# Four-layer decoder stack mixing attention, state-space and expert feed-forward blocks

A Trainium2 kernel in Tile, and a series of changes to it. Each change is traced through the code, then its result is given.

The kernel keeps 2048 tokens in SBUF as four groups of four 128-token tiles and runs each layer over them in place in `self.x[g]`. In the first two attention layers `prologue` projects a group's queries, keys and values, and `staggered` then walks the 16 tiles: `maxima16` (in `l0_attn` alone) and `scores16` on TensorE, `exponentials16` with its `Exp` on ScalarE, and `combine16`, a generator advanced in four parts, for values, normalisation and output projection. PSUM is split into four one-bank `b1` slots and two two-bank `b2` slots, while SBUF tiles such as `kbm` (one slot) and `v32` (six slots) rotate by tag. Semaphores follow from the tracked accesses, slots of one tag are granted in code order, and matmuls issued directly one after another through `pinned` keep their written order.

## The inputs

The reference program's inputs, by name, type and shape:

~~~text
x: float32 [16, 128, 256]
ctx_768: float32 [16, 128, 192]
L0_attn_Wq: float32 [256, 256]
L0_attn_bq: float32 [256]
L0_attn_Wk: float32 [256, 256]
L0_attn_bk: float32 [256]
L0_attn_Wv: float32 [256, 256]
L0_attn_bv: float32 [256]
L0_attn_Wo: float32 [256, 256]
L0_attn_bo: float32 [256]
L0_xattn_Wq: float32 [256, 256]
L0_xattn_bq: float32 [256]
L0_xattn_Wk: float32 [192, 256]
L0_xattn_bk: float32 [256]
L0_xattn_Wv: float32 [192, 256]
L0_xattn_bv: float32 [256]
L0_xattn_Wo: float32 [256, 256]
L0_xattn_bo: float32 [256]
L0_xattn_ln_gamma: float32 [256]
L0_xattn_ln_beta: float32 [256]
L0_ffn_Wr: float32 [256, 32]
L0_ffn_br: float32 [32]
L0_ffn_Wg_s: float32 [256, 128]
L0_ffn_bg_s: float32 [128]
L0_ffn_Wu_s: float32 [256, 128]
L0_ffn_bu_s: float32 [128]
L0_ffn_Wd_s: float32 [128, 256]
L0_ffn_bd_s: float32 [256]
L0_ffn_Wg: float32 [32, 256, 128]
L0_ffn_bg: float32 [32, 128]
L0_ffn_Wu: float32 [32, 256, 128]
L0_ffn_bu: float32 [32, 128]
L0_ffn_Wd: float32 [32, 128, 256]
L0_ffn_bd: float32 [32, 256]
L1_attn_W_q: float32 [256, 256]
L1_attn_W_k: float32 [256, 256]
L1_attn_W_v: float32 [256, 256]
L1_attn_W_o: float32 [256, 256]
L1_attn_centers: float32 [16, 64, 16]
L1_attn_log_scales: float32 [16, 64]
L1_attn_amplitudes: float32 [16, 64]
L1_xattn_Wq: float32 [256, 1024]
L1_xattn_Wk: float32 [192, 1024]
L1_xattn_Wv: float32 [192, 1024]
L1_xattn_Wo: float32 [1024, 256]
L1_xattn_bo: float32 [256]
L1_ffn_w_gate: float32 [1024, 256]
L1_ffn_w_up: float32 [1024, 256]
L1_ffn_w_down: float32 [256, 1024]
L2_attn_norm_w: float32 [256]
L2_attn_out_w_blk: float32 [256, 512]
L2_attn_out_b_blk: float32 [256]
L2_attn_f_in_w: float32 [1288, 256]
L2_attn_f_conv_w: float32 [768, 4]
L2_attn_f_conv_b: float32 [768]
L2_attn_f_dt_bias: float32 [8]
L2_attn_f_A_log: float32 [8]
L2_attn_f_D: float32 [8]
L2_attn_f_gnorm_w: float32 [512]
L2_attn_f_out_w: float32 [256, 512]
L2_attn_b_in_w: float32 [1288, 256]
L2_attn_b_conv_w: float32 [768, 4]
L2_attn_b_conv_b: float32 [768]
L2_attn_b_dt_bias: float32 [8]
L2_attn_b_A_log: float32 [8]
L2_attn_b_D: float32 [8]
L2_attn_b_gnorm_w: float32 [512]
L2_attn_b_out_w: float32 [256, 512]
L2_xattn_Wq: float32 [256, 512]
L2_xattn_Wk: float32 [192, 512]
L2_xattn_Wv: float32 [192, 512]
L2_xattn_Wout: float32 [512, 256]
L2_xattn_bout: float32 [256]
L2_ffn_Wg: float32 [256, 8]
L2_ffn_W1: float32 [8, 256, 512]
L2_ffn_W2: float32 [8, 512, 256]
L3_attn_proj_w: float32 [256, 256]
L3_attn_proj_b: float32 [256]
L3_attn_wq: float32 [16, 16, 16]
L3_attn_wk: float32 [16, 16, 16]
L3_xattn_Wq: float32 [256, 512]
L3_xattn_Wk: float32 [192, 512]
L3_xattn_Wv: float32 [192, 512]
L3_xattn_Wo: float32 [512, 256]
L3_xattn_bo: float32 [256]
L3_ffn_W_fc: float32 [1024, 256]
L3_ffn_b_fc: float32 [1024]
L3_ffn_A_fc: float32 [16, 256]
L3_ffn_B_fc: float32 [1024, 16]
L3_ffn_W_proj: float32 [256, 1024]
L3_ffn_b_proj: float32 [256]
L3_ffn_A_proj: float32 [16, 1024]
L3_ffn_B_proj: float32 [256, 16]
~~~

## The kernel

This version passes the check below. Parts that the changes do not touch are left out, as marked.

~~~python
from contextlib import ExitStack
import concourse.bass as bass
import concourse.tile as tile
from concourse import bass_isa, mybir
from concourse.masks import make_identity
from concourse._compat import with_exitstack
F = mybir.dt.float32
BF = mybir.dt.bfloat16
U32 = mybir.dt.uint32
AF = mybir.ActivationFunctionType
ALU = mybir.AluOpType
AX = mybir.AxisListType
PSUM = bass.MemoryType.PSUM
P = 128
B = 16
T = B * P
DM = 256
DC = 192
NG = 4
GB = B // NG
GT = GB * P
EPS = 1e-5
MAGIC = 12582912.0
NEG = -1.0e30
class Decoder:
    def __init__(self, ctx, tc, a, out):
        self.tc, self.nc, self.a, self.out = tc, tc.nc, a, out
        nc = self.nc
        pool = lambda name, bufs, **k: ctx.enter_context(tc.tile_pool(name=name, bufs=bufs, **k))
# ... lines 30 to 38 left out
        for g in range(NG):
            xt = const.tile([P, GB, DM], F, tag=f"x{g}", name=f"x{g}")
            nc.sync.dma_start(out=xt, in_=xv[g])
            self.x.append(xt)
        self.col = const.tile([P, a["cols"].shape[1]], F, tag="cols", name="cols")
        nc.sync.dma_start(out=self.col, in_=a["cols"])
        self.ident = const.tile([P, P], F, tag="ident", name="ident")
        make_identity(nc, self.ident)
        self.identb = const.tile([P, P], BF, tag="identb", name="identb")
        nc.vector.tensor_copy(self.identb, self.ident)
        self.ones = const.tile([P, P], F, tag="ones", name="ones")
        nc.gpsimd.memset(self.ones, 1.0)
        self.eps = const.tile([P, 1], F, tag="eps", name="eps")
        nc.gpsimd.memset(self.eps, EPS)
        self.tri = {}
        for name, step, mult in (("up", 1, -1), ("low", -1, 1)):
            t = const.tile([P, P], F, tag=f"tri_{name}", name=f"tri_{name}")
# ... lines 56 to 59 left out
        self.hmask = const.tile([P, 8], F, tag="hmask", name="hmask")
# ... lines 61 to 66 left out
        self.par = const.tile([P, 2], F, tag="par", name="par")
        nc.vector.tensor_reduce(self.par, self.hmask.rearrange("p (h two) -> p two h", two=2), AX.X, ALU.add)
        self.bc = const.tile([P, a["bcast"].shape[1]], F, tag="bcast", name="bcast")
        nc.sync.dma_start(out=self.bc, in_=a["bcast"].to_broadcast([P, a["bcast"].shape[1]]))
        self.ctx0 = const.tile([P, T], F, tag="ctx0", name="ctx0")
        self.ctx1 = const.tile([DC - P, T], F, tag="ctx1", name="ctx1")
    def open_psum(self):
        self.psum = ExitStack()
        self.ps = self.psum.enter_context(self.tc.tile_pool(name="psum", bufs=1, space=PSUM))
    def close_psum(self):
        self.psum.close()
    def b1(self, name="b1"):
        return self.ps.tile([P, 512], F, tag="b1", name=name, bufs=4)
    def b2(self, name="b2"):
        return self.ps.tile([P, 1024], F, tag="b2", name=name, bufs=2)
    def small(self, shape, name, dt=F, bufs=None):
        return self.sm.tile(shape, dt, tag=f"{name}_{'x'.join(map(str, shape))}", name=name, bufs=bufs)
    def evac(self, out, in_):
        self.flip ^= 1
        if self.flip:
            self.nc.vector.tensor_copy(out, in_)
        else:
            self.nc.scalar.copy(out, in_)
    def slot(self, shape, name):
        return self.wp.tile(shape, F, tag="w8", name=name, bufs=7)
    def load_into(self, dst, key):
        src = self.a[key]
        rows = src.shape[0]
        full = rows // P
        self.nc.sync.dma_start(out=dst[:, 0:full, :], in_=src[0 : full * P, :].rearrange("(c p) n -> p c n", p=P))
        if rows % P:
            self.nc.sync.dma_start(out=dst[0 : rows % P, full, :], in_=src[full * P : rows, :])
    def load(self, key, chunks=None):
        rows, n = self.a[key].shape
        w = self.slot([P, -(-rows // P), n], key)
        self.load_into(w, key)
        return w
    def load4(self, keys):
        w = self.slot([P, len(keys), 2, DM], keys[0])
        for i, key in enumerate(keys):
            self.load_into(w[:, i], key)
        return [w[:, i] for i in range(len(keys))]
    def row(self, key):
        r = self.wp.tile([1, DM], F, tag="row", name=key, bufs=6)
        self.nc.sync.dma_start(out=r, in_=self.a[key])
        return r
    def brow(self, wk, key):
        r = wk.tile([P, DM], F, tag=key, name=key)
        self.nc.sync.dma_start(out=r, in_=self.a[key].to_broadcast([P, DM]))
        return r
    def c(self, name):
        lo, n = COLS[name]
        return self.col[:, lo : lo + n]
    def b(self, name):
        lo, n = BCAST[name]
        return self.bc[:, lo : lo + n]
    def mm(self, out, pairs, bias=None):
        n = len(pairs)
        for i, (lhsT, rhs) in enumerate(pairs):
            self.nc.tensor.matmul(out, lhsT, rhs, start=i == 0, stop=i == n - 1 and bias is None)
        if bias is not None:
            self.nc.tensor.matmul(out, self.ones[0:1, 0 : out.shape[0]], bias, start=False, stop=True)
    def ctx_l(self, w, lo, hi, cols):
        return [(w[:, 0, lo:hi], self.ctx0[:, cols]), (w[0 : DC - P, 1, lo:hi], self.ctx1[:, cols])]
    def ctx_r(self, w, lo, hi, cols):
        return [(self.ctx0[:, cols], w[:, 0, lo:hi]), (self.ctx1[:, cols], w[0 : DC - P, 1, lo:hi])]
    def transpose_group(self, src, dst, width=DM, shift=None):
        for k in range(width // P):
            ps = self.b1("tr")
            for t in range(GB):
                self.nc.tensor.transpose(ps[:, t * P : (t + 1) * P], src[:, t, k * P : (k + 1) * P], self.ident)
            if shift is None:
                self.evac(dst[:, k, :], ps)
            else:
                self.nc.vector.tensor_scalar(dst[:, k, :], ps, shift, None, ALU.add)
    def rsqrt(self, out, in_, scale=1.0):
        self.nc.scalar.activation(out, in_, AF.Sqrt, bias=self.eps[:, 0:1], scale=scale)
        self.nc.vector.reciprocal(out, out)
    def norm_tokens(self, src, dst, engine=None):
        nc = self.nc
        st = self.small([P, GB, 6], "bnst")
        mv = self.small([P, GB, 2], "bnmv")
        rs = self.small([P, GB], "rstd")
        for t in range(GB):
            nc.vector.bn_stats(st[:, t, :], src[:, t, :])
            nc.vector.bn_aggr(mv[:, t, :], st[:, t, :])
        self.rsqrt(rs, mv[:, :, 1])
        for t in range(GB):
            (engine or nc.vector).tensor_scalar(
                dst[:, t, :], src[:, t, :], mv[:, t, 0:1], rs[:, t : t + 1], ALU.subtract, ALU.mult
            )
    def layernorm(self, g, engine=None):
        h = self.hp.tile([P, GB, DM], F, tag="h", name="h", bufs=2)
        self.norm_tokens(self.x[g], h, engine)
        return h
    def hidden_T(self, h, shift=None):
        hT = self.hp.tile([P, 2, GT], F, tag="hT", name="hT", bufs=5)
        self.transpose_group(h, hT, shift=shift)
        return hT
    def add_x(self, g, t, ps):
        self.nc.vector.tensor_tensor(self.x[g][:, t, :], self.x[g][:, t, :], ps, ALU.add)
    def project_out(self, wk, c, wo, bias, done):
        nch = c.shape[1] // P
        cT = wk.tile([P, nch, P], F, tag="cT", name="cT", bufs=2)
        for k0 in range(0, nch, 4):
            k1 = min(nch, k0 + 4)
            ps = self.b1("ctr")
            for k in range(k0, k1):
                self.nc.tensor.transpose(ps[:, (k - k0) * P : (k - k0 + 1) * P], c[:, k * P : (k + 1) * P], self.ident)
            self.evac(cT[:, k0:k1, :].rearrange("p c n -> p (c n)"), ps[:, 0 : (k1 - k0) * P])
        po = self.b1("proj")[:, 0:DM]
        self.mm(po, [(cT[:, k, :], wo[:, k, :]) for k in range(nch)], bias)
        done(po)
    def values16(self, wk, pairs_of, bias):
        nc = self.nc
        v = wk.tile([P, GB, 16, 17], F, tag="v16", name="v16", bufs=2)
        nc.gpsimd.memset(v[:, :, :, 16:17], 1.0)
        for t in range(GB):
            ps = self.b1("v")[:, 0:DM]
            self.mm(ps, pairs_of(t), bias)
            self.evac(v[:, t, :, 0:16], ps.rearrange("p (h d) -> p h d", h=16))
        return v
    def pinned(self, *a, **k):
        self.tc.keep_in_program_order(self.nc.tensor.matmul(*a, **k))
    def pinned_transpose(self, out, in_):
        self.tc.keep_in_program_order(self.nc.tensor.transpose(out, in_, self.ident))
    def values32(self, wk, pairs, bias):
        nc = self.nc
        v = wk.tile([P, 16, 32], F, tag="v32", name="v32", bufs=6)
        nc.gpsimd.memset(v[:, :, 16:32], 0.0)
        nc.gpsimd.memset(v[:, :, 16:17], 1.0)
        ps = self.b1("v")[:, 0:DM]
        self.mm(ps, pairs)
        nc.vector.tensor_tensor(
            v[:, :, 0:16], ps.rearrange("p (h d) -> p h d", h=16), bias.rearrange("p (h d) -> p h d", h=16), ALU.add
        )
        return v
    def maxima16(self, qb, kbm, s):
        nc = self.nc
        nm = self.small([P, 2, 4, 2], "nm", BF)
        tiles = [self.b1("s16") for _ in range(4)]
        for ps in tiles:
            self.pinned(ps, self.identb, self.cmask, start=True, stop=False)
        for half in range(2):
            for r in range(4):
                rows = slice(32 * r, 32 * r + 32)
                self.pinned(
                    tiles[r][:, 256 * half : 256 * half + 256].rearrange("p (a k) -> p a k", a=2),
                    qb[rows, half, s],
                    kbm[rows, half, :, s],
                    start=False,
                    stop=half == 1,
                )
        for r in range(4):
            nc.vector.tensor_reduce(
                nm[:, :, r, :], tiles[r].rearrange("p (h a k) -> p h a k", h=2, a=2), AX.X, ALU.max, negate=True
            )
        return nm
    def scores16(self, qm, kT, s, more):
        tiles = [self.b2("st16").rearrange("p (r h a q) -> p r h a q", r=2, h=2, a=2) for _ in range(2)]
        for half in range(2):
            for r in range(4):
                rows = slice(32 * r, 32 * r + 32)
                self.pinned(
                    tiles[r // 2][:, r % 2, half],
                    kT[rows, half, s],
                    qm[rows, half, :, s],
                    start=half == 0,
                    stop=half == 1 and not more,
                )
        return tiles
    def exponentials16(self, wk, tiles, scale, nm):
        nc = self.nc
        if nm is not None:
            for r in range(4):
                for half in range(2):
                    for i in range(2):
                        self.pinned(
                            tiles[r // 2][:, r % 2, half, i],
                            nm[:, half, r, i : i + 1].to_broadcast([P, P]),
                            self.identb,
                            start=False,
                            stop=half == 1 and i == 1,
                        )
        es = []
        for i, st in enumerate(tiles):
            e = wk.tile([P, 2, 2, 2, P], F, tag=f"e16{i}", name=f"e16{i}", bufs=2)
            nc.scalar.activation(
                e.rearrange("p r h a q -> p (r h a q)"), st.rearrange("p r h a q -> p (r h a q)"), AF.Exp, scale=scale
            )
            if nm is not None:
                flat = e.rearrange("p r h a q -> p (r h a) q")
                nc.gpsimd.affine_select(
                    out=flat, in_=flat, pattern=[[0, 8], [1, P]], compare_op=ALU.is_ge, fill=0.0, base=0, channel_multiplier=-1
                )
            es.append(e)
        return es
    def combine16(self, wk, es, v, wo, done):
        nc = self.nc
        ps = self.b1("o16")
        for k, (half, i) in enumerate(((0, 0), (1, 0), (0, 1), (1, 1))):
            n = 2 * half + i
            for j in range(4):
                self.pinned(
                    ps[32 * j : 32 * j + 32, n * P : (n + 1) * P],
                    v[:, 4 * n + j, :],
                    es[i][:, j // 2, half, j % 2, :],
                    start=k == 0,
                    stop=k == 3,
                )
        o = wk.tile([P, 512], F, tag="oT", name="oT", bufs=2)
        nc.scalar.copy(o, ps)
        yield
        ps = self.b1("o16t")
        for n in range(4):
            self.pinned_transpose(ps[:, n * P : (n + 1) * P], o[:, n * P : (n + 1) * P])
        po = ps.rearrange("p (h d) -> p h d", h=16)
        c = wk.tile([P, DM], F, tag="c", name="c", bufs=2)
        r = self.small([P, 16], "rsum")
        nc.vector.reciprocal(r, po[:, :, 16])
        nc.vector.tensor_tensor(
            c.rearrange("p (h d) -> p h d", h=16), po[:, :, 0:16], r.unsqueeze(2).to_broadcast([P, 16, 16]), ALU.mult
        )
        yield
        ps = self.b1("ctr")[:, 0:DM]
        for k in range(2):
            self.pinned_transpose(ps[:, k * P : (k + 1) * P], c[:, k * P : (k + 1) * P])
        cT = wk.tile([P, DM], F, tag="cT", name="cT", bufs=2)
        nc.vector.tensor_copy(cT, ps)
        yield
        ps = self.b1("proj")[:, 0:DM]
        for k in range(2):
            self.pinned(ps, cT[:, k * P : (k + 1) * P], wo[:, k, :], start=k == 0, stop=k == 1)
        done(ps)
        yield
    def staggered(self, prologue, maxima, scores, exponentials, combine):
        state = {0: prologue(0)}
        nm = maxima(state[0], 0) if maxima else None
        parts = {}
        def part(n):
            if n in parts:
                next(parts[n])
        for n in range(B + 3):
            g, t = divmod(n, GB)
            if n < B:
                st = scores(state[g], t)
            part(n - 3)
            part(n - 2)
            if n < B:
                es = exponentials(state[g], t, st, nm)
                if maxima and n + 1 < B:
                    nm = maxima(state[(n + 1) // GB], (n + 1) % GB)
            if 0 < n <= B:
                parts[n - 1] = combine(state[(n - 1) // GB], (n - 1) // GB, (n - 1) % GB, last)
                part(n - 1)
            last = es
            part(n - 2)
            if t == GB - 2 and g + 1 < NG:
                state[g + 1] = prologue(g + 1)
    def normalize(self, c, po, heads, d, eps=None):
        nc = self.nc
        r = self.small([P, heads], "rsum")
        if eps is None:
            nc.vector.reciprocal(r, po[:, :, d])
        else:
            nc.vector.tensor_scalar(r, po[:, :, d], eps, None, ALU.add)
            nc.vector.reciprocal(r, r)
        nc.vector.tensor_tensor(
            c.rearrange("p (h d) -> p h d", h=heads), po[:, :, 0:d], r.unsqueeze(2).to_broadcast([P, heads, d]), ALU.mult
        )
    def l0_attn(self):
        nc = self.nc
        wq, wk_, wv, wo = self.load4(["L0_attn_Wq", "L0_attn_Wk", "L0_attn_Wv", "L0_attn_Wo"])
        self.nc.sync.dma_start(out=self.ctx0, in_=self.a["ctxT"][0:P, :])
        self.nc.sync.dma_start(out=self.ctx1, in_=self.a["ctxT"][P:DC, :])
        with self.tc.tile_pool(name="l0a", bufs=1) as wk:
            bv, bo = self.brow(wk, "L0_attn_bv"), self.brow(wk, "L0_attn_bo")
            cm = wk.tile([P, 4, P], BF, tag="cmask", name="cmask")
# ... lines 345 to 347 left out
            )
            self.cmask = cm.rearrange("p h k -> p (h k)")
            bqm = wk.tile([P, 2, 2], F, tag="bqm", name="bqm")
            nc.vector.tensor_tensor(
                bqm,
                self.c("L0_attn_bq").unsqueeze(2).to_broadcast([P, 2, 2]),
                self.par.unsqueeze(1).to_broadcast([P, 2, 2]),
                ALU.mult,
            )
            bk = self.c("L0_attn_bk")
            T4 = lambda t: slice(t * P, (t + 1) * P)
            def prologue(g):
                hT = self.hidden_T(self.layernorm(g))
                nc.gpsimd.tensor_tensor(self.x[g], self.x[g], bo.unsqueeze(1).to_broadcast([P, GB, DM]), ALU.add)
                qm = wk.tile([P, 2, 2, GT], F, tag="qm", name="qm", bufs=2)
                qb = wk.tile([P, 2, GT], BF, tag="qb", name="qb", bufs=2)
                kT = wk.tile([P, 2, GT], F, tag="kT", name="kT", bufs=2)
                kbm = wk.tile([P, 2, 2, GT], BF, tag="kbm", name="kbm", bufs=1)
                for half in range(2):
                    cols = slice(half * P, (half + 1) * P)
                    ps = self.b1("qT")
                    self.mm(ps, [(wq[:, k, cols], hT[:, k, :]) for k in range(2)])
                    nc.vector.tensor_scalar(
                        qm[:, half, 0, :], ps, self.c("L0_attn_bq")[:, half : half + 1], self.par[:, 0:1], ALU.add, ALU.mult
                    )
                    nc.scalar.activation(
                        qm[:, half, 1, :], ps, AF.Identity, scale=self.par[:, 1:2], bias=bqm[:, half, 1:2]
                    )
                    nc.gpsimd.tensor_tensor(qb[:, half, :], qm[:, half, 0, :], qm[:, half, 1, :], ALU.add)
                    ps = self.b1("kT")
                    self.mm(ps, [(wk_[:, k, cols], hT[:, k, :]) for k in range(2)])
                    nc.vector.tensor_scalar(kT[:, half, :], ps, bk[:, half : half + 1], None, ALU.add)
                    for i in range(2):
                        nc.gpsimd.tensor_scalar(kbm[:, half, i, :], kT[:, half, :], self.par[:, i : i + 1], None, ALU.mult)
                v = [self.values32(wk, [(hT[:, k, T4(t)], wv[:, k, :]) for k in range(2)], bv) for t in range(GB)]
                return qm, qb, kT, kbm, v
            self.staggered(
                prologue,
                lambda s, t: self.maxima16(s[1], s[3], T4(t)),
                lambda s, t: self.scores16(s[0], s[2], T4(t), True),
                lambda s, t, st, nm: self.exponentials16(wk, st, 0.25, nm),
                lambda s, g, t, es: self.combine16(wk, es, s[4][t], wo, lambda ps: self.add_x(g, t, ps)),
            )
    def l0_xattn(self):
        nc = self.nc
        wq, wk_, wv, wo = self.load4(["L0_xattn_Wq", "L0_xattn_Wk", "L0_xattn_Wv", "L0_xattn_Wo"])
        gamma, beta = self.b("ln_gamma"), self.b("ln_beta")
        T4 = lambda t: slice(t * P, (t + 1) * P)
        def over_length(n, scale):
            nc.vector.tensor_scalar(n, n, 1e-24, None, ALU.max)
            nc.scalar.activation(n, n, AF.Sqrt, scale=scale)
            nc.vector.reciprocal(n, n)
        with self.tc.tile_pool(name="l0x", bufs=1) as wk:
            bq, bv, bo = (self.brow(wk, f"L0_xattn_{n}") for n in ("bq", "bv", "bo"))
            def prologue(g):
                kT = wk.tile([P, 2, GT], F, tag="kT", name="kT", bufs=2)
                sq = self.hp.tile([P, 2, GT], F, tag="hT", name="ksq", bufs=5)
                for half in range(2):
                    ps = self.b1("kT")
                    self.mm(ps, self.ctx_l(wk_, half * P, (half + 1) * P, slice(g * GT, (g + 1) * GT)))
                    nc.vector.tensor_scalar(kT[:, half, :], ps, self.c("L0_xattn_bk")[:, half : half + 1], None, ALU.add)
                    nc.scalar.activation(sq[:, half, :], kT[:, half, :], AF.Square)
                ps = self.b1("ksum")[:, 0:GB]
                for t in range(GB):
                    self.mm(ps[:, t : t + 1], [(sq[:, half, T4(t)], self.ones[:, 0:1]) for half in range(2)])
                rk = self.small([P, GB], "rk")
                nc.vector.tensor_copy(rk, ps)
                over_length(rk, 16.0)
                v = [
                    self.values32(wk, self.ctx_r(wv, 0, DM, slice(g * GT + t * P, g * GT + (t + 1) * P)), bv)
                    for t in range(GB)
                ]
                hT = self.hidden_T(self.layernorm(g))
                qp = wk.tile([P, GB, DM], F, tag="qp", name="qp", bufs=2)
                n = self.small([P, GB], "l2n")
                junk = wk.tile([P, DM], BF, tag="junk", name="junk", bufs=1)
                for t in range(GB):
                    ps = self.b1("qp")[:, 0:DM]
                    self.mm(ps, [(hT[:, k, T4(t)], wq[:, k, :]) for k in range(2)])
                    nc.vector.tensor_tensor(qp[:, t, :], ps, bq, ALU.add)
                    nc.scalar.activation(junk, qp[:, t, :], AF.Square, accum_out=n[:, t : t + 1])
                over_length(n, 1.0)
                u = self.hp.tile([P, GB, DM], F, tag="h", name="unit", bufs=2)
                for t in range(GB):
                    nc.gpsimd.tensor_scalar(u[:, t, :], qp[:, t, :], n[:, t : t + 1], None, ALU.mult)
                qm = wk.tile([P, 2, 2, GT], F, tag="qm", name="qm", bufs=2)
                for half in range(2):
                    ps = self.b1("utr")
                    for t in range(GB):
                        nc.tensor.transpose(ps[:, T4(t)], u[:, t, half * P : (half + 1) * P], self.ident)
                    nc.vector.tensor_scalar(qm[:, half, 0, :], ps, self.par[:, 0:1], None, ALU.mult)
                    nc.scalar.activation(qm[:, half, 1, :], ps, AF.Copy, scale=self.par[:, 1:2])
                nc.gpsimd.tensor_tensor(qp, qp, bo.unsqueeze(1).to_broadcast([P, GB, DM]), ALU.add)
                return qm, kT, rk, v, qp
            def combine(s, g, t, es):
                qp = s[4]
                def done(ps):
                    nc.vector.tensor_tensor(qp[:, t, :], qp[:, t, :], ps, ALU.add)
                    if t == GB - 1:
                        self.norm_tokens(qp, qp)
                        nc.gpsimd.tensor_tensor(qp, qp, gamma.unsqueeze(1).to_broadcast([P, GB, DM]), ALU.mult)
                        nc.gpsimd.tensor_tensor(qp, qp, beta.unsqueeze(1).to_broadcast([P, GB, DM]), ALU.add)
                        nc.gpsimd.tensor_tensor(self.x[g], self.x[g], qp, ALU.add)
                return self.combine16(wk, es, s[3][t], wo, done)
            self.staggered(
                prologue,
                None,
                lambda s, t: self.scores16(s[0], s[1], T4(t), False),
                lambda s, t, st, nm: self.exponentials16(wk, st, s[2][:, t : t + 1], None),
                combine,
            )
    def l0_ffn(self):
        nc = self.nc
        E, K = 32, 8
        wr = self.wp.tile([P, 2, E], F, tag="wr", name="wr")
        self.load_into(wr, "L0_ffn_Wr")
        bd = self.wp.tile([E, DM], F, tag="bd", name="bd")
        nc.sync.dma_start(out=bd, in_=self.a["L0_ffn_bd"])
        bds = self.row("L0_ffn_bd_s")
        def expert(e):
            w = self.slot([P, 3, DM], "expert")
            a = self.a
            gu = [a["L0_ffn_Wg_s"], a["L0_ffn_Wu_s"]] if e < 0 else [a["L0_ffn_Wg"][e], a["L0_ffn_Wu"][e]]
            for i, src in enumerate(gu):
                nc.sync.dma_start(
                    out=w[:, i, :].rearrange("p (c n) -> p c n", c=2), in_=src.rearrange("(c p) n -> p c n", p=P)
                )
            nc.sync.dma_start(out=w[:, 2, :], in_=a["L0_ffn_Wd_s"] if e < 0 else a["L0_ffn_Wd"][e])
            return w
        with self.tc.tile_pool(name="l0f", bufs=1) as wk:
            hTs = []
            w_all = wk.tile([P, B * E + P], F, tag="w_all", name="w_all")
            nc.gpsimd.memset(w_all[:, B * E :], 0.0)
            for g in range(NG):
# ... lines 482 to 486 left out
                aff = wk.tile([P, GB, E], F, tag="aff", name="aff", bufs=2)
# ... lines 488 to 492 left out
                rest = wk.tile([P, GB, E], F, tag="rest", name="rest", bufs=2)
# ... lines 494 to 508 left out
            for g in range(NG):
# ... lines 510 to 513 left out
                wT = wk.tile([E, GT], F, tag="wT", name="wT", bufs=2)
# ... lines 515 to 519 left out
            for e in range(-1, E):
# ... lines 521 to 523 left out
                for g in range(NG):
# ... lines 525 to 527 left out
                    gs = wk.tile([P, GT], F, tag="gs", name="gs", bufs=3)
# ... lines 529 to 540 left out
    def l1_attn(self):
# ... lines 542 to 548 left out
        with self.tc.tile_pool(name="l1a", bufs=1) as wk:
            c2row = wk.tile([1, 2, 512], F, tag="c2row", name="c2row")
            nc2 = wk.tile([P, 8], F, tag="nc2", name="nc2")
            am = wk.tile([P, 8, 2], F, tag="am", name="am")
            with self.tc.tile_pool(name="l1prep", bufs=1) as pp:
# ... lines 554 to 558 left out
                c2 = pp.tile([P, 1024], F, tag="c2", name="c2")
# ... lines 560 to 579 left out
            for g in range(NG):
                hT = self.hidden_T(self.layernorm(g))
                qk, sq = [], []
                for name, w in (("qT", wq), ("kT", wk_)):
                    dst = wk.tile([P, 2, GT], F, tag=name, name=name)
                    d2 = wk.tile([P, 2, GT], F, tag=f"{name}2", name=f"{name}2")
# ... lines 586 to 593 left out
                qa = wk.tile([P, 8, GT], F, tag="qa", name="qa")
# ... lines 595 to 600 left out
                for t in range(GB):
# ... lines 602 to 609 left out
                    ka = wk.tile([P, 1024], F, tag="ka", name="ka", bufs=2)
# ... lines 611 to 618 left out
                    va = wk.tile([P, 272], F, tag="va", name="va", bufs=2)
# ... lines 620 to 628 left out
                    c = wk.tile([P, DM], F, tag="c", name="c", bufs=2)
                    self.normalize(c, po.rearrange("p (h d) -> p h d", h=16), 16, 16, eps=1e-6)
                    self.project_out(wk, c, wo, None, lambda ps: self.add_x(g, t, ps))
    def xattn64(self, H, names, bias, tag):
        nc = self.nc
        NC = H // 2
        wq, wk_, wv, wo = (self.load(n) for n in names)
        bo = self.row(bias)
        with self.tc.tile_pool(name=tag, bufs=1) as wk:
            for g in range(NG):
                gs = slice(g * GT, (g + 1) * GT)
                kT = wk.tile([P, NC, GT], F, tag="kT", name="kT")
# ... lines 641 to 645 left out
                qT = wk.tile([P, NC, GT], F, tag="qT", name="qT")
# ... lines 647 to 650 left out
                for t in range(GB):
                    s = slice(t * P, (t + 1) * P)
                    v = wk.tile([P, H, 65], F, tag="v64", name="v64", bufs=2)
# ... lines 654 to 658 left out
                    c = wk.tile([P, H * 64], F, tag="c", name="c", bufs=2)
# ... lines 660 to 662 left out
    def attend64(self, wk, qT, kT, v, s, n, c):
# ... lines 664 to 678 left out
        e = wk.tile([P, 2, 4, P], F, tag="e64", name="e64", bufs=2)
# ... lines 680 to 686 left out
    def l1_xattn(self):
        self.xattn64(16, [f"L1_xattn_{n}" for n in ("Wq", "Wk", "Wv", "Wo")], "L1_xattn_bo", "l1x")
    def quantized(self, src, out, unit, engine):
        nc = self.nc
        nt = src.shape[1]
        nc.vector.tensor_reduce(unit, src, AX.X, ALU.max, apply_absolute_value=True)
        nc.vector.tensor_scalar(unit, unit, 1e-5, 1.0 / 127.0, ALU.max, ALU.mult)
        q = self.small([P, nt], "qscale")
        nc.vector.reciprocal(q, unit)
        for t in range(nt):
            engine.tensor_scalar(out[:, t, :], src[:, t, :], q[:, t : t + 1], MAGIC, ALU.mult, ALU.add)
    def l1_ffn(self):
        nc = self.nc
        ws = [self.load(f"L1_ffn_{n}") for n in ("w_gate", "w_up", "w_down")]
        with self.tc.tile_pool(name="l1f", bufs=1) as wk:
            mean = wk.tile([P, 3], F, tag="mean", name="mean")
            part = wk.tile([P, 3], F, tag="part", name="part")
            wsc = wk.tile([P, 3], F, tag="wsc", name="wsc")
            shift = wk.tile([P, 1], F, tag="shift", name="shift")
# ... lines 706 to 718 left out
            for i, w in enumerate(ws):
# ... lines 720 to 722 left out
                t = wk.tile(list(w.shape), BF, tag=f"wb{i}", name=f"wb{i}")
# ... lines 724 to 726 left out
            for g in range(NG):
# ... lines 728 to 730 left out
                hT = wk.tile([P, 2, GT], BF, tag="hTb", name="hTb", bufs=2)
# ... lines 732 to 735 left out
                for t in range(GB):
                    y = wk.tile([P, 1, 1024], F, tag="gy", name="gy", bufs=3)
                    for n in range(2):
# ... lines 739 to 745 left out
                        up = wk.tile([P, 512], F, tag="up", name="up", bufs=2)
# ... lines 747 to 751 left out
                    yT = wk.tile([P, 8, P], BF, tag="yT", name="yT", bufs=2)
# ... lines 753 to 764 left out
    def l2_attn(self):
        nc = self.nc
        CH, NH = 768, 8
# ... lines 768 to 777 left out
        with self.tc.tile_pool(name="l2a", bufs=1) as wk:
# ... lines 779 to 782 left out
            pw = wk.tile([P, 2, 4, DM], F, tag="pw", name="pw")
# ... lines 784 to 788 left out
            na = wk.tile([P, 2, NH], F, tag="na", name="na")
# ... lines 790 to 793 left out
            for d, t in (("f", "low"), ("b", "up")):
                after[d] = wk.tile([P, P], F, tag=f"after_{d}", name=f"after_{d}")
                nc.vector.tensor_tensor(after[d], self.tri[t], self.ident, ALU.subtract)
            for g in range(NG):
# ... lines 798 to 800 left out
                junk = wk.tile([P, DM], F, tag="junk", name="junk", bufs=2)
# ... lines 802 to 814 left out
                dt = wk.tile([P, 2, GB, NH], F, tag="dt", name="dt", bufs=2)
                da = wk.tile([P, 2, GB, NH], F, tag="da", name="da", bufs=2)
# ... lines 817 to 843 left out
    def mamba(self, wk, g, i, d, hT, wz, wx, dt, da, upto, after, pw, bias):
        nc = self.nc
        NH = 8
        xs = wk.tile([P, 6, GT], F, tag="xs", name="xs", bufs=1)
        cw, cbias = self.c(f"L2_{d}_conv_w"), self.c(f"L2_{d}_conv_b")
        for ch in range(6):
            ps = self.b1("xBC")
            self.mm(ps, [(wx[:, k, ch * P : (ch + 1) * P], hT[:, k, :]) for k in range(2)])
            xc = wk.tile([P, GB, P + 3], F, tag="xc", name="xc", bufs=2)
# ... lines 853 to 855 left out
            acc = wk.tile([P, GB, P], F, tag="acc", name="acc", bufs=2)
# ... lines 857 to 864 left out
        z = wk.tile([P, GB, 512], F, tag="z", name="z", bufs=1)
# ... lines 866 to 870 left out
        for t in range(GB):
# ... lines 872 to 874 left out
            cbm = wk.tile([P, P], F, tag="cbm", name="cbm", bufs=2)
            nc.vector.tensor_tensor(cbm, ps, upto, ALU.mult)
            rd = wk.tile([P, NH, P], F, tag="rd", name="rd", bufs=1)
# ... lines 878 to 885 left out
            w = wk.tile([P, NH, P], F, tag="w", name="w", bufs=2)
# ... lines 887 to 891 left out
            xt = wk.tile([P, NH, 64], F, tag="xt", name="xt", bufs=2)
            nc.scalar.copy(xt.rearrange("p h d -> p (h d)"), px)
            xd = wk.tile([P, NH, 64], F, tag="xd", name="xd", bufs=2)
# ... lines 895 to 909 left out
    def l2_xattn(self):
        self.xattn64(8, [f"L2_xattn_{n}" for n in ("Wq", "Wk", "Wv", "Wout")], "L2_xattn_bout", "l2x")
    def l2_ffn(self):
        nc = self.nc
        E, CAP = 8, T // 8
        NB = B + E - 1
        I32 = mybir.dt.int32
        wg = self.wp.tile([P, 2, E], F, tag="wg2", name="wg2")
# ... lines 918 to 920 left out
        with self.tc.tile_pool(name="l2f", bufs=1) as wk:
            tile_ = lambda shape, name, dt=F, bufs=1: wk.tile(shape, dt, tag=name, name=name, bufs=bufs)
# ... lines 923 to 992 left out
            def ranks(mask):
                nc.vector.tensor_copy(run[0][:, 8:, :], mask)
                for i, k in enumerate((1, 2, 4, 8)):
                    src, dst = run[i % 2], run[1 - i % 2]
                    nc.vector.tensor_tensor(dst[:, 8:, :], src[:, 8:, :], src[:, 8 - k : 8 + B - k, :], ALU.add)
                ps = self.b1("rank")
                self.mm(ps[:, 0 : B * E], [(upb, flat(mask)), (onesb, flat(run[0][:, 7 : 7 + B, :]))])
                self.mm(ps[:, B * E : (B + 1) * E], [(onesb, run[0][:, 7 + B, :])])
                return ps[:, 0 : B * E].rearrange("p (t e) -> p t e", e=E), ps[:, B * E : (B + 1) * E]
# ... lines 1002 to 1068 left out
            for b in range(NB):
                if b % 4 == 0:
                    k = min(4, NB - b)
                    hb = wk.tile([P, 4, DM], F, tag="hb", name="hb", bufs=2)
# ... lines 1073 to 1088 left out
                hT = wk.tile([P, 2, P], F, tag="hTs", name="hTs", bufs=3)
# ... lines 1090 to 1092 left out
                y = wk.tile([P, 512], F, tag="y", name="y", bufs=2)
# ... lines 1094 to 1097 left out
                yT = wk.tile([P, 4, P], F, tag="yT", name="yT", bufs=2)
# ... lines 1099 to 1101 left out
                yo = wk.tile([P, DM], F, tag="yo", name="yo", bufs=2)
                nc.scalar.copy(yo, po)
                nc.scalar.dma_start(out=ys[b * P : (b + 1) * P, :], in_=yo)
            for t in range(B):
                back = wk.tile([P, DM], F, tag="back", name="back", bufs=4)
# ... lines 1107 to 1111 left out
    def l3_attn(self):
# ... lines 1113 to 1118 left out
        with self.tc.tile_pool(name="l3a", bufs=1) as wk:
            one16 = wk.tile([P, 4], F, tag="one16", name="one16")
# ... lines 1121 to 1123 left out
            slot1 = wk.tile([P, 1], F, tag="slot1", name="slot1")
            nc.vector.tensor_reduce(slot1, one16, AX.X, ALU.add)
            mts = []
            for i in range(2):
                mt = wk.tile([P, GB, P], F, tag=f"mt{i}", name=f"mt{i}")
                nc.gpsimd.memset(mt, 0.0)
                mts.append(mt)
            v = wk.tile([P, B, 16, 32], F, tag="v", name="v")
# ... lines 1132 to 1147 left out
            with self.tc.tile_pool(name="l3ps", bufs=1, space=PSUM) as pp:
                self.l3_units(wk, pp, wqk, pT, v, slot1, mts)
            self.open_psum()
    def l3_units(self, wk, pp, wqk, pT, v, slot1, mts):
        nc = self.nc
        r = lambda j: slice(32 * j, 32 * j + 32)
        one = lambda name: pp.tile([P, 512], F, tag="one", name=name, bufs=3)
        heads = {}
        def pinned(*a, **k):
            self.tc.keep_in_program_order(nc.tensor.matmul(*a, **k))
        def project(hg):
            half, o = hg // 2, (hg % 2) * P
            qT, kT = (self.slot([P, T], n) for n in ("qT", "kT"))
            qb, kb = (self.hp.tile([P, T], BF, tag="hT", name=n, bufs=5) for n in ("qb", "kb"))
# ... lines 1162 to 1171 left out
        def shift(u):
            hg, g = divmod(u, NG)
            qT, mt = heads[hg][0], mts[u % 2]
            ps = one("mT")
            for t in range(GB):
                nc.tensor.transpose(ps[:, t * P : (t + 1) * P], mt[:, t, :], self.ident)
            gs = slice(g * GT, (g + 1) * GT)
            nc.vector.tensor_tensor(qT[:, gs], qT[:, gs], ps, ALU.add)
        def maxima():
            for u in range(16):
                hg, g = divmod(u, NG)
                if g == 0:
                    project(hg)
                qT, kT, qb, kb = heads[hg]
                for t in range(GB):
                    mx = self.small([P, 4, 4], "mx")
                    for c in range(16):
                        kc, j = divmod(c, 4)
                        ps = one("smax")
                        pinned(
                            ps,
                            qb[r(j), (g * GB + t) * P : (g * GB + t + 1) * P],
                            kb[r(j), kc * 512 : (kc + 1) * 512],
                            start=True,
                            stop=True,
                        )
                        nc.vector.tensor_reduce(mx[:, kc, j : j + 1], ps, AX.X, ALU.max)
                        if c == 15:
                            nc.vector.tensor_reduce(
                                mts[u % 2][:, t, :].rearrange("p (j s) -> p j s", j=4)[:, :, 16],
                                mx.rearrange("p k j -> p j k"),
                                AX.X,
                                ALU.max,
                                negate=True,
                            )
                        if c % 2:
                            yield
                shift(u)
        def finish(u, sb):
# ... lines 1211 to 1217 left out
            c = wk.tile([P, GB, 64], F, tag="c", name="c", bufs=1)
# ... lines 1219 to 1227 left out
        def values(u, kt, e, acc):
            for j in range(4):
                pinned(acc[r(j), :], v[:, kt, 4 * (u // NG) + j, :], e[:, j, :], start=kt == 0, stop=kt == B - 1)
            if kt == B - 1:
                sb = wk.tile([P, GT], F, tag="sb", name="sb", bufs=1)
                nc.scalar.copy(sb, acc)
                return u, sb
        for u in range(16):
# ... lines 1236 to 1238 left out
            for kt in range(B):
                ks = slice(kt * P, (kt + 1) * P)
                e = wk.tile([P, 4, GT], F, tag="e", name="e", bufs=3)
                for jj in (1, 0):
                    next(mxs, None)
                    ps = pp.tile([P, 2, GT], F, tag="st", name="st", bufs=2)
# ... lines 1245 to 1255 left out
                if acc is None:
                    acc = pp.tile([P, GT], F, tag="acc", name="acc", bufs=1)
                before = u, kt, e, acc
        finish(*values(*before))
    def l3_xattn(self):
        self.xattn64(8, [f"L3_xattn_{n}" for n in ("Wq", "Wk", "Wv", "Wo")], "L3_xattn_bo", "l3x")
    def l3_ffn(self):
# ... lines 1263 to 1266 left out
        with self.tc.tile_pool(name="l3f", bufs=1) as wk:
            lora = {}
            for n, shape in (("A_fc", DM), ("BT_fc", 1024), ("A_proj", 1024), ("BT_proj", DM)):
                lora[n] = wk.tile([16, shape], F, tag=n, name=n)
                nc.sync.dma_start(out=lora[n], in_=self.a[f"L3_{n}"])
            mx = wk.tile([P, 2], F, tag="mx", name="mx")
# ... lines 1273 to 1276 left out
            sc = wk.tile([P, 2], F, tag="sc", name="sc")
            inv = wk.tile([P, 2], F, tag="inv", name="inv")
# ... lines 1279 to 1295 left out
            for g in range(NG):
                hT = self.hidden_T(self.layernorm(g))
                y = wk.tile([P, 8, GT], F, tag="y", name="y", bufs=2)
# ... lines 1299 to 1307 left out
LAYERS = [
# ... lines 1309 to 1311 left out
def kernel_body(ctx: ExitStack, tc: tile.TileContext, a: dict, out: bass.AP):
    d = Decoder(ctx, tc, a, out)
    for name in LAYERS:
        getattr(d, name)()
    d.close_psum()
COLS = {}
BCAST = {}
# ... lines 1319 to 1397 left out
def kernel(**inputs):
# ... lines 1399 to 1402 left out
    for name, v in _layout(inputs).items():
        arrays[f"in_{name}_dram"] = v
        aps[name] = nc.dram_tensor(f"in_{name}_dram", v.shape, mybir.dt.from_np(v.dtype), kind="ExternalInput").ap()
    out = nc.dram_tensor("out_0_dram", (T, DM), F, kind="ExternalOutput").ap()
# ... lines 1407 to 1411 left out
~~~

## The check

Each version is built for the chip and then run in the instruction-level simulator with its race detector on. The run must end, and the outputs must be finite and agree with the reference within bounds. A version can fail by a data race (a PSUM bank conflict among them), a semaphore race, a deadlock, NaN or inf, wrong values, a read of memory that it has not written, or a refusal by the build. The simulator fills memory that was never written with NaN and refuses most reads of bytes that still belong to an earlier tile. Tile gives a tile its slot at its first write; tiles of one tag take their slots in the order in which the code first writes them, while other ready work may be reordered; a deadlock over slots is found when the kernel is built.

## Change 1, to the kernel above

~~~diff
--- before.py
+++ after.py
@@ -188,8 +188,6 @@
         return v
     def pinned(self, *a, **k):
         self.tc.keep_in_program_order(self.nc.tensor.matmul(*a, **k))
-    def pinned_transpose(self, out, in_):
-        self.tc.keep_in_program_order(self.nc.tensor.transpose(out, in_, self.ident))
     def values32(self, wk, pairs, bias):
         nc = self.nc
         v = wk.tile([P, 16, 32], F, tag="v32", name="v32", bufs=6)
@@ -222,7 +220,8 @@
                 nm[:, :, r, :], tiles[r].rearrange("p (h a k) -> p h a k", h=2, a=2), AX.X, ALU.max, negate=True
             )
         return nm
-    def scores16(self, qm, kT, s, more):
+    def exponentials16(self, wk, qm, kT, s, scale, nm):
+        nc = self.nc
         tiles = [self.b2("st16").rearrange("p (r h a q) -> p r h a q", r=2, h=2, a=2) for _ in range(2)]
         for half in range(2):
             for r in range(4):
@@ -232,11 +231,8 @@
                     kT[rows, half, s],
                     qm[rows, half, :, s],
                     start=half == 0,
-                    stop=half == 1 and not more,
-                )
-        return tiles
-    def exponentials16(self, wk, tiles, scale, nm):
-        nc = self.nc
+                    stop=half == 1 and nm is None,
+                )
         if nm is not None:
             for r in range(4):
                 for half in range(2):
@@ -276,10 +272,9 @@
                 )
         o = wk.tile([P, 512], F, tag="oT", name="oT", bufs=2)
         nc.scalar.copy(o, ps)
-        yield
         ps = self.b1("o16t")
         for n in range(4):
-            self.pinned_transpose(ps[:, n * P : (n + 1) * P], o[:, n * P : (n + 1) * P])
+            nc.tensor.transpose(ps[:, n * P : (n + 1) * P], o[:, n * P : (n + 1) * P], self.ident)
         po = ps.rearrange("p (h d) -> p h d", h=16)
         c = wk.tile([P, DM], F, tag="c", name="c", bufs=2)
         r = self.small([P, 16], "rsum")
@@ -287,42 +282,22 @@
         nc.vector.tensor_tensor(
             c.rearrange("p (h d) -> p h d", h=16), po[:, :, 0:16], r.unsqueeze(2).to_broadcast([P, 16, 16]), ALU.mult
         )
-        yield
-        ps = self.b1("ctr")[:, 0:DM]
-        for k in range(2):
-            self.pinned_transpose(ps[:, k * P : (k + 1) * P], c[:, k * P : (k + 1) * P])
-        cT = wk.tile([P, DM], F, tag="cT", name="cT", bufs=2)
-        nc.vector.tensor_copy(cT, ps)
-        yield
-        ps = self.b1("proj")[:, 0:DM]
-        for k in range(2):
-            self.pinned(ps, cT[:, k * P : (k + 1) * P], wo[:, k, :], start=k == 0, stop=k == 1)
-        done(ps)
-        yield
-    def staggered(self, prologue, maxima, scores, exponentials, combine):
+        self.project_out(wk, c, wo, None, done)
+    def staggered(self, prologue, maxima, exponentials, combine):
         state = {0: prologue(0)}
-        nm = maxima(state[0], 0) if maxima else None
-        parts = {}
-        def part(n):
-            if n in parts:
-                next(parts[n])
-        for n in range(B + 3):
+        nm = maxima(state[0], 0, 0) if maxima else None
+        last = None
+        for n in range(B):
             g, t = divmod(n, GB)
-            if n < B:
-                st = scores(state[g], t)
-            part(n - 3)
-            part(n - 2)
-            if n < B:
-                es = exponentials(state[g], t, st, nm)
-                if maxima and n + 1 < B:
-                    nm = maxima(state[(n + 1) // GB], (n + 1) % GB)
-            if 0 < n <= B:
-                parts[n - 1] = combine(state[(n - 1) // GB], (n - 1) // GB, (n - 1) % GB, last)
-                part(n - 1)
-            last = es
-            part(n - 2)
+            es = exponentials(state[g], g, t, nm)
             if t == GB - 2 and g + 1 < NG:
                 state[g + 1] = prologue(g + 1)
+            if maxima and n + 1 < B:
+                nm = maxima(state[(n + 1) // GB], (n + 1) // GB, (n + 1) % GB)
+            if last is not None:
+                combine(*last)
+            last = state[g], g, t, es
+        combine(*last)
     def normalize(self, c, po, heads, d, eps=None):
         nc = self.nc
         r = self.small([P, heads], "rsum")
@@ -383,9 +358,8 @@
                 return qm, qb, kT, kbm, v
             self.staggered(
                 prologue,
-                lambda s, t: self.maxima16(s[1], s[3], T4(t)),
-                lambda s, t: self.scores16(s[0], s[2], T4(t), True),
-                lambda s, t, st, nm: self.exponentials16(wk, st, 0.25, nm),
+                lambda s, g, t: self.maxima16(s[1], s[3], T4(t)),
+                lambda s, g, t, nm: self.exponentials16(wk, s[0], s[2], T4(t), 0.25, nm),
                 lambda s, g, t, es: self.combine16(wk, es, s[4][t], wo, lambda ps: self.add_x(g, t, ps)),
             )
     def l0_xattn(self):
@@ -441,19 +415,18 @@
                 return qm, kT, rk, v, qp
             def combine(s, g, t, es):
                 qp = s[4]
-                def done(ps):
-                    nc.vector.tensor_tensor(qp[:, t, :], qp[:, t, :], ps, ALU.add)
-                    if t == GB - 1:
-                        self.norm_tokens(qp, qp)
-                        nc.gpsimd.tensor_tensor(qp, qp, gamma.unsqueeze(1).to_broadcast([P, GB, DM]), ALU.mult)
-                        nc.gpsimd.tensor_tensor(qp, qp, beta.unsqueeze(1).to_broadcast([P, GB, DM]), ALU.add)
-                        nc.gpsimd.tensor_tensor(self.x[g], self.x[g], qp, ALU.add)
-                return self.combine16(wk, es, s[3][t], wo, done)
+                self.combine16(
+                    wk, es, s[3][t], wo, lambda ps: nc.vector.tensor_tensor(qp[:, t, :], qp[:, t, :], ps, ALU.add)
+                )
+                if t == GB - 1:
+                    self.norm_tokens(qp, qp)
+                    nc.gpsimd.tensor_tensor(qp, qp, gamma.unsqueeze(1).to_broadcast([P, GB, DM]), ALU.mult)
+                    nc.gpsimd.tensor_tensor(qp, qp, beta.unsqueeze(1).to_broadcast([P, GB, DM]), ALU.add)
+                    nc.gpsimd.tensor_tensor(self.x[g], self.x[g], qp, ALU.add)
             self.staggered(
                 prologue,
                 None,
-                lambda s, t: self.scores16(s[0], s[1], T4(t), False),
-                lambda s, t, st, nm: self.exponentials16(wk, st, s[2][:, t : t + 1], None),
+                lambda s, g, t, nm: self.exponentials16(wk, s[0], s[1], T4(t), s[2][:, t : t + 1], None),
                 combine,
             )
     def l0_ffn(self):
~~~

The change replaces the generator pipeline of `staggered` with plain calls, merges `scores16` into `exponentials16`, ends `combine16` in `project_out`, and issues `prologue(g + 1)` before the next `maxima` and pending `combine`. Two things are to be checked: whether the single `kbm` slot is free of readers issued after that `prologue`, and whether the six `v32` slots suffice while the pending `combine` still has to read `v`.

`kbm` is made with `bufs=1`. At n = 2 the loop calls `prologue(1)` before `maxima` of tile 3, which reads the `kbm` of group 0. The new `kbm` waits for matmuls written behind it, but its first reader is `maxima` of tile 4, so that wait alone closes no circle.

`v32` has six slots. Only `combine` of tile 0 precedes, so `v` of tiles 1, 2 and 3 holds three and the first three `values32` calls of `prologue(1)` take the rest. The fourth needs the `v` that `combine` of tile 1 reads, and that call follows `maxima`. Meanwhile its unpinned matmuls fill their `b1("v")` tile, which cannot be evacuated.

Three `b1` slots remain for four `s16` tiles. `maxima16` opens all four before accumulating into any, and `pinned` holds that order. The fourth opening waits for the `v` tile, that tile for a `v32` slot, and that slot for `combine` of tile 1, whose pinned matmuls stand behind the fourth opening. The circle is closed.

Verdict: it deadlocks.

Result: the version deadlocked.

~~~text
DeadlockException: Deadlock detected!
Tile expert_4070 (needed by I-4071, InstDMACopy from kernel.py::445) is waiting for a slot of tag 'w8' of pool 'weights' (bufs=7); all of that tag's slots are held by L0_attn_Wq_104, L0_xattn_Wq_1918, expert_3702, expert_3766, expert_3842, expert_3918, expert_3994.
Tile L3_ffn_b_proj_24860 (needed by I-24861, InstDMACopy from kernel.py::111) is waiting for a slot of tag 'row' of pool 'weights' (bufs=6); all of that tag's slots are held by L0_ffn_bd_s_3363, L1_xattn_bo_7419, L2_attn_out_b_blk_10822, L2_xattn_bout_13498, L3_attn_proj_b_16285, L3_xattn_bo_23534.
[cut]
~~~

## Change 2, to the kernel above

~~~diff
--- before.py
+++ after.py
@@ -188,8 +188,6 @@
         return v
     def pinned(self, *a, **k):
         self.tc.keep_in_program_order(self.nc.tensor.matmul(*a, **k))
-    def pinned_transpose(self, out, in_):
-        self.tc.keep_in_program_order(self.nc.tensor.transpose(out, in_, self.ident))
     def values32(self, wk, pairs, bias):
         nc = self.nc
         v = wk.tile([P, 16, 32], F, tag="v32", name="v32", bufs=6)
@@ -222,7 +220,8 @@
                 nm[:, :, r, :], tiles[r].rearrange("p (h a k) -> p h a k", h=2, a=2), AX.X, ALU.max, negate=True
             )
         return nm
-    def scores16(self, qm, kT, s, more):
+    def exponentials16(self, wk, qm, kT, s, scale, nm):
+        nc = self.nc
         tiles = [self.b2("st16").rearrange("p (r h a q) -> p r h a q", r=2, h=2, a=2) for _ in range(2)]
         for half in range(2):
             for r in range(4):
@@ -232,11 +231,8 @@
                     kT[rows, half, s],
                     qm[rows, half, :, s],
                     start=half == 0,
-                    stop=half == 1 and not more,
-                )
-        return tiles
-    def exponentials16(self, wk, tiles, scale, nm):
-        nc = self.nc
+                    stop=half == 1 and nm is None,
+                )
         if nm is not None:
             for r in range(4):
                 for half in range(2):
@@ -276,10 +272,9 @@
                 )
         o = wk.tile([P, 512], F, tag="oT", name="oT", bufs=2)
         nc.scalar.copy(o, ps)
-        yield
         ps = self.b1("o16t")
         for n in range(4):
-            self.pinned_transpose(ps[:, n * P : (n + 1) * P], o[:, n * P : (n + 1) * P])
+            nc.tensor.transpose(ps[:, n * P : (n + 1) * P], o[:, n * P : (n + 1) * P], self.ident)
         po = ps.rearrange("p (h d) -> p h d", h=16)
         c = wk.tile([P, DM], F, tag="c", name="c", bufs=2)
         r = self.small([P, 16], "rsum")
@@ -287,42 +282,22 @@
         nc.vector.tensor_tensor(
             c.rearrange("p (h d) -> p h d", h=16), po[:, :, 0:16], r.unsqueeze(2).to_broadcast([P, 16, 16]), ALU.mult
         )
-        yield
-        ps = self.b1("ctr")[:, 0:DM]
-        for k in range(2):
-            self.pinned_transpose(ps[:, k * P : (k + 1) * P], c[:, k * P : (k + 1) * P])
-        cT = wk.tile([P, DM], F, tag="cT", name="cT", bufs=2)
-        nc.vector.tensor_copy(cT, ps)
-        yield
-        ps = self.b1("proj")[:, 0:DM]
-        for k in range(2):
-            self.pinned(ps, cT[:, k * P : (k + 1) * P], wo[:, k, :], start=k == 0, stop=k == 1)
-        done(ps)
-        yield
-    def staggered(self, prologue, maxima, scores, exponentials, combine):
+        self.project_out(wk, c, wo, None, done)
+    def staggered(self, prologue, maxima, exponentials, combine):
         state = {0: prologue(0)}
-        nm = maxima(state[0], 0) if maxima else None
-        parts = {}
-        def part(n):
-            if n in parts:
-                next(parts[n])
-        for n in range(B + 3):
+        nm = maxima(state[0], 0, 0) if maxima else None
+        last = None
+        for n in range(B):
             g, t = divmod(n, GB)
-            if n < B:
-                st = scores(state[g], t)
-            part(n - 3)
-            part(n - 2)
-            if n < B:
-                es = exponentials(state[g], t, st, nm)
-                if maxima and n + 1 < B:
-                    nm = maxima(state[(n + 1) // GB], (n + 1) % GB)
-            if 0 < n <= B:
-                parts[n - 1] = combine(state[(n - 1) // GB], (n - 1) // GB, (n - 1) % GB, last)
-                part(n - 1)
-            last = es
-            part(n - 2)
+            es = exponentials(state[g], g, t, nm)
+            if maxima and n + 1 < B:
+                nm = maxima(state[(n + 1) // GB], (n + 1) // GB, (n + 1) % GB)
+            if last is not None:
+                combine(*last)
             if t == GB - 2 and g + 1 < NG:
                 state[g + 1] = prologue(g + 1)
+            last = state[g], g, t, es
+        combine(*last)
     def normalize(self, c, po, heads, d, eps=None):
         nc = self.nc
         r = self.small([P, heads], "rsum")
@@ -383,9 +358,8 @@
                 return qm, qb, kT, kbm, v
             self.staggered(
                 prologue,
-                lambda s, t: self.maxima16(s[1], s[3], T4(t)),
-                lambda s, t: self.scores16(s[0], s[2], T4(t), True),
-                lambda s, t, st, nm: self.exponentials16(wk, st, 0.25, nm),
+                lambda s, g, t: self.maxima16(s[1], s[3], T4(t)),
+                lambda s, g, t, nm: self.exponentials16(wk, s[0], s[2], T4(t), 0.25, nm),
                 lambda s, g, t, es: self.combine16(wk, es, s[4][t], wo, lambda ps: self.add_x(g, t, ps)),
             )
     def l0_xattn(self):
@@ -441,19 +415,18 @@
                 return qm, kT, rk, v, qp
             def combine(s, g, t, es):
                 qp = s[4]
-                def done(ps):
-                    nc.vector.tensor_tensor(qp[:, t, :], qp[:, t, :], ps, ALU.add)
-                    if t == GB - 1:
-                        self.norm_tokens(qp, qp)
-                        nc.gpsimd.tensor_tensor(qp, qp, gamma.unsqueeze(1).to_broadcast([P, GB, DM]), ALU.mult)
-                        nc.gpsimd.tensor_tensor(qp, qp, beta.unsqueeze(1).to_broadcast([P, GB, DM]), ALU.add)
-                        nc.gpsimd.tensor_tensor(self.x[g], self.x[g], qp, ALU.add)
-                return self.combine16(wk, es, s[3][t], wo, done)
+                self.combine16(
+                    wk, es, s[3][t], wo, lambda ps: nc.vector.tensor_tensor(qp[:, t, :], qp[:, t, :], ps, ALU.add)
+                )
+                if t == GB - 1:
+                    self.norm_tokens(qp, qp)
+                    nc.gpsimd.tensor_tensor(qp, qp, gamma.unsqueeze(1).to_broadcast([P, GB, DM]), ALU.mult)
+                    nc.gpsimd.tensor_tensor(qp, qp, beta.unsqueeze(1).to_broadcast([P, GB, DM]), ALU.add)
+                    nc.gpsimd.tensor_tensor(self.x[g], self.x[g], qp, ALU.add)
             self.staggered(
                 prologue,
                 None,
-                lambda s, t: self.scores16(s[0], s[1], T4(t), False),
-                lambda s, t, st, nm: self.exponentials16(wk, st, s[2][:, t : t + 1], None),
+                lambda s, g, t, nm: self.exponentials16(wk, s[0], s[1], T4(t), s[2][:, t : t + 1], None),
                 combine,
             )
     def l0_ffn(self):
~~~

The change replaces the generator pipeline of `staggered` with plain calls, merges `scores16` into `exponentials16`, ends `combine16` in `project_out`, and issues `prologue(g + 1)` after the next `maxima` and pending `combine`. Two things are to be checked: whether every reader of the `kbm` and `v32` slots that `prologue` reuses precedes it, and whether the four `b1` slots keep rotating with pinned and unpinned matmuls mixed.

At n = 2, where `prologue(1)` is called, `maxima` has been written for tiles 0 to 3, which are all the readers of group 0's `kbm`. `combine` has been written for tiles 0 and 1, so only `v` of tiles 2 and 3 is still to be read. That is two slots, and the four `values32` calls take the other four of six. The counts repeat at n = 6 and n = 10, because the older group's last `combine` comes at n = 4 and n = 8.

`maxima16` needs all four `b1` slots at once. The `b1` tile written last before it is `proj`, a prologue's `v` or an earlier `s16`, emptied by `done`, into a `v32` that has its slot, or by `tensor_reduce`; a prologue's `tr`, `qT` and `kT` are emptied by the lines after their matmuls. `combine16` takes `o16`, `o16t`, `ctr` and `proj`, each emptied by the lines right after it. Slots go in code order and `pinned` puts a matmul only behind TensorE work written earlier, so every wait points back in the code and no circle forms. All 16 tiles are combined, the last after the loop.

Verdict: it passes the check.

Result: the version passed the check.

## Change 3, to the kernel above

~~~diff
--- before.py
+++ after.py
@@ -206,7 +206,7 @@
         nm = self.small([P, 2, 4, 2], "nm", BF)
         tiles = [self.b1("s16") for _ in range(4)]
         for ps in tiles:
-            self.pinned(ps, self.identb, self.cmask, start=True, stop=False)
+            nc.tensor.matmul(ps, self.identb, self.cmask, start=True, stop=False)
         for half in range(2):
             for r in range(4):
                 rows = slice(32 * r, 32 * r + 32)
~~~

The change issues the `cmask` matmuls that open the four `s16` tiles in `maxima16` as ordinary matmuls instead of through `pinned`. Two things are to be checked: whether each `start=True` matmul still precedes the pinned accumulating matmuls into its bank, and whether `s16` tiles that take `b1` slots earlier can always be released without waiting on work that needs a later `b1` slot.

An `s16` tile is 512 fp32 per partition, one 2 KiB bank. Its opening matmul writes all 512 columns on 128 partitions, and two accumulating matmuls then write its halves of 256. They overlap the opening's bytes, so the tracked write-after-write dependency puts them behind it, pinned or not. The Trainium skill's page "TensorE: Matmul & The Clock Gate" states that matmuls start and complete in program order, so the clear comes first in every bank.

An opening may now run ahead of the pinned matmuls of `exponentials16`, and its tile then holds a `b1` slot while its own accumulations are still to run. In an iteration the code before `maxima` writes `proj` and `o16t`, which got their `b1` slots earlier because slots go in code order, and `st16`, which uses `b2`. `o16` and `ctr` come after `maxima`. The four `s16` tiles fill four slots and leave through eight accumulations and four `tensor_reduce`, none of which waits for `o16` or `ctr`. Every wait points back in the code.

Verdict: it passes the check.

Result: the version passed the check.

## Change 4, on top of change 2

~~~diff
--- before.py
+++ after.py
@@ -186,8 +186,6 @@
             self.mm(ps, pairs_of(t), bias)
             self.evac(v[:, t, :, 0:16], ps.rearrange("p (h d) -> p h d", h=16))
         return v
-    def pinned(self, *a, **k):
-        self.tc.keep_in_program_order(self.nc.tensor.matmul(*a, **k))
     def values32(self, wk, pairs, bias):
         nc = self.nc
         v = wk.tile([P, 16, 32], F, tag="v32", name="v32", bufs=6)
@@ -204,11 +202,11 @@
         nm = self.small([P, 2, 4, 2], "nm", BF)
         tiles = [self.b1("s16") for _ in range(4)]
         for ps in tiles:
-            self.pinned(ps, self.identb, self.cmask, start=True, stop=False)
+            nc.tensor.matmul(ps, self.identb, self.cmask, start=True, stop=False)
         for half in range(2):
             for r in range(4):
                 rows = slice(32 * r, 32 * r + 32)
-                self.pinned(
+                nc.tensor.matmul(
                     tiles[r][:, 256 * half : 256 * half + 256].rearrange("p (a k) -> p a k", a=2),
                     qb[rows, half, s],
                     kbm[rows, half, :, s],
@@ -226,7 +224,7 @@
         for half in range(2):
             for r in range(4):
                 rows = slice(32 * r, 32 * r + 32)
-                self.pinned(
+                nc.tensor.matmul(
                     tiles[r // 2][:, r % 2, half],
                     kT[rows, half, s],
                     qm[rows, half, :, s],
@@ -237,7 +235,7 @@
             for r in range(4):
                 for half in range(2):
                     for i in range(2):
-                        self.pinned(
+                        nc.tensor.matmul(
                             tiles[r // 2][:, r % 2, half, i],
                             nm[:, half, r, i : i + 1].to_broadcast([P, P]),
                             self.identb,
@@ -263,7 +261,7 @@
         for k, (half, i) in enumerate(((0, 0), (1, 0), (0, 1), (1, 1))):
             n = 2 * half + i
             for j in range(4):
-                self.pinned(
+                nc.tensor.matmul(
                     ps[32 * j : 32 * j + 32, n * P : (n + 1) * P],
                     v[:, 4 * n + j, :],
                     es[i][:, j // 2, half, j % 2, :],
@@ -290,12 +288,12 @@
         for n in range(B):
             g, t = divmod(n, GB)
             es = exponentials(state[g], g, t, nm)
+            if t == GB - 2 and g + 1 < NG:
+                state[g + 1] = prologue(g + 1)
             if maxima and n + 1 < B:
                 nm = maxima(state[(n + 1) // GB], (n + 1) // GB, (n + 1) % GB)
             if last is not None:
                 combine(*last)
-            if t == GB - 2 and g + 1 < NG:
-                state[g + 1] = prologue(g + 1)
             last = state[g], g, t, es
         combine(*last)
     def normalize(self, c, po, heads, d, eps=None):
~~~

The change removes `pinned`, issues the matmuls of `maxima16`, `exponentials16` and `combine16` as ordinary ones, and moves `prologue(g + 1)` ahead of `maxima` and `combine` in `staggered`. Two things are to be checked: whether the `start=True` matmul of each bank and quadrant still precedes the others there, and whether the `kbm`, `v32` and `b1` slots can be released without a circular wait around the moved `prologue`.

In `maxima16` the opening matmul covers its whole bank. In `exponentials16` each bank gets half 0 with `start=half == 0`, then half 1 on other columns. In `combine16`, `start=k == 0` goes first to each quadrant. Matmuls into one bank of a tile are serialized in code order without pinning, and TensorE completes them in order, so every clear precedes the rest.

At n = 2 `v` of tiles 1, 2 and 3 and three new tiles fill `v32`. The fourth waits for `combine` of tile 1, and its `b1("v")` stays held, leaving three `b1` slots. The first `s16` tile needs only its own opening and two accumulations before `tensor_reduce` empties it, and the fourth opens in that slot. `maxima` of tile 3 thus finishes with the old `kbm`. `o16` of tile 1 then gets a slot, its matmuls read the old `v`, and the fourth `v32` is granted. In `l0_xattn`, `tr`, `qp` and `utr` rotate through the same three slots until `o16`.

Verdict: it passes the check.

Result: the version passed the check.

## Change 5, on top of change 2

~~~diff
--- before.py
+++ after.py
@@ -272,9 +272,10 @@
                 )
         o = wk.tile([P, 512], F, tag="oT", name="oT", bufs=2)
         nc.scalar.copy(o, ps)
+        yield
         ps = self.b1("o16t")
         for n in range(4):
-            nc.tensor.transpose(ps[:, n * P : (n + 1) * P], o[:, n * P : (n + 1) * P], self.ident)
+            self.pinned_transpose(ps[:, n * P : (n + 1) * P], o[:, n * P : (n + 1) * P])
         po = ps.rearrange("p (h d) -> p h d", h=16)
         c = wk.tile([P, DM], F, tag="c", name="c", bufs=2)
         r = self.small([P, 16], "rsum")
~~~

The change inserts a `yield` in `combine16` after the copy into `o`, and issues the four transposes of `o` through `self.pinned_transpose`. Two things are to be checked: whether the callers of `combine16`, reached through `staggered`'s `combine(*last)`, run its body to the end for every tile, and whether `pinned_transpose` is a method that `Decoder` has in this version.

A `yield` in a function body turns each call into the making of a generator, and no line of the body runs until that is advanced. `staggered` here calls `combine(*last)` as a bare statement. In `l0_attn` the lambda hands it the generator, which is dropped; in `l0_xattn`, `combine` drops what `self.combine16(` returns. For all 16 tiles of both layers the `o16` matmuls, `project_out` and `done` are never issued.

The version it starts from has deleted `pinned_transpose` from `Decoder`, so `self.pinned_transpose(` is a second fault. It would raise an error if reached, but it stands behind the `yield` in a body that is never entered, so it is not met.

The build therefore goes through. In `l0_attn`, `x[g]` gains `bo` and no attention term. In `l0_xattn` the lines under `if t == GB - 1:` still run and normalise a `qp` without its attention term. All operands they read were written, so the outputs are finite and wrong.

Verdict: it gives wrong values.

Result: the version gave wrong values.

~~~text
output 0 (16, 128, 256): relative error 6.830e-01 (under 2e-2 is asked for); farthest at (0, 108, 139): -17.314340591430664 for 12.670496940612793
~~~
